# A change to a kernel

A Trainium2 kernel in raw Bass. Each change is traced through the code before it is run; then its result is given, and at the end why.

## The inputs

From the reference program:

~~~python
kernel_name = 'mk_macaron_d1_jaxref_r4_0ed17a'
~~~

The reference program's inputs, by name, type and shape:

~~~text
L0_attn_x: float32 [4, 1024, 512]
L0_attn_W_in: float32 [2048, 512]
L0_attn_conv_w: float32 [1024, 4]
L0_attn_conv_b: float32 [1024]
L0_attn_Wx: float32 [160, 1024]
L0_attn_dt_ln_w: float32 [128]
L0_attn_b_ln_w: float32 [16]
L0_attn_c_ln_w: float32 [16]
L0_attn_Wdt: float32 [1024, 128]
L0_attn_dt_bias: float32 [1024]
L0_attn_A: float32 [1024, 16]
L0_attn_D: float32 [1024]
L0_attn_Wout: float32 [512, 1024]
L0_ffn_gate_w: float32 [1408, 512]
L0_ffn_up_w: float32 [1408, 512]
L0_ffn_down_w: float32 [512, 1408]
L0_ffn_gate_s: float32 [1408]
L0_ffn_up_s: float32 [1408]
L0_ffn_down_s: float32 [512]
~~~

## The kernel

This version passes the check below. Parts that the changes do not touch are left out, as marked.

~~~python
from contextlib import ExitStack
import numpy as np
import concourse.bass as bass
from concourse import mybir
P = 128
TC = 512
NCH = 8
H = 512
NI = 8
N = 16
J = 11
R = 128
HALO = 3
SLOTS = 3
LO = "pool"
DWELL = 12.0
LAG = 3
T0 = "act"
DSUB = "pool"
TADD = "pool"
PMUL = "dve"
NT = 2
RANK = {"z": {}, "l": dict(pe=0, act=0, dve=0, pool=0), "c": dict(act=1, dve=1, pool=1),
        "m": dict(pe=1, act=1, dve=1, pool=1), "d": dict(act=2, dve=2, pool=2),
        "t": dict(pe=0, dve=3, act=3), "s": dict(act=4, dve=4, pool=4)}
GU, DN, WIN, WO = 0, 2 * J, 3 * J, 3 * J + 16
NPIECE = 3 * J + 16 + 8
EPS = 1e-5
F32 = mybir.dt.float32
F32R = mybir.dt.float32r
ALU = mybir.AluOpType
ACT = mybir.ActivationFunctionType
C_GS, C_US, C_DS, C_CW, C_CB, C_DTB, C_D, C_A = 0, 11, 22, 26, 58, 66, 74, 82
C_TLN = 210
NCONST = 211
class Counter:
    def __init__(self, handle):
        self.handle = handle
        self.n = 0
    def up(self, by):
        self.n += by
        return (self, self.n)
def span(eng, n, block):
    if eng == "pe":
        return 0.107 if block else max(n, 64) / 2400.0
    if eng == "act":
        return 0.22 + n / 1200.0
    if eng == "dve":
        return 0.12 + n / 960.0
    return 0.12 + n / 460.0
class Thread:
    def __init__(self, rank, streams, counter, name, engines):
        self.rank = rank
        self.streams = streams
        self.c = {e: counter(f"{name}_{e}") for e in engines}
    def put(self, eng, key, waits, fn, sem, time, table=None):
        waits = [w for w in waits if w is not None]
        self.streams.setdefault((eng, key), (self.rank, []))[1].append((waits, fn, sem, time, table))
    def op(self, eng, fn, *waits, n=TC, table=None):
        done = self.c[eng].up(1)
        self.put(eng, id(self), waits, fn, (self.c[eng], 1), span(eng, n, False), table)
        return done
    def matmul(self, fn, *waits, n=TC, block=False, last=False):
        done = self.c["pe"].up(1) if last else None
        self.put("pe", id(self), waits, fn, (self.c["pe"], 1) if last else None, span("pe", n, block))
        return done
    def dma(self, counter, out, in_, *waits):
        done = counter.up(16)
        size = 4
        for d in out.shape:
            size *= d
        self.put("sp", id(counter), waits, lambda e: e.dma_start(out, in_), (counter, 16), size / 370e3)
        return done
# ... lines 74 to 77 left out
    table = [None]
    switched = [0.0]
    dma = [0.0]
# ... lines 81 to 137 left out
def play(eng, items, passed):
    for waits, fn, sem, _ in items:
        for counter, value in waits:
            if passed.get(counter, 0) < value:
                passed[counter] = value
                eng.wait_ge(counter.handle, value)
        ins = fn(eng)
        if sem is not None:
            ins.then_inc(sem[0].handle, sem[1])
def macaron(nc, x_in, wp_in, wx_in, wdt_in, const_in, lnw_in, ds_in, ident_in, out):
    ctx = ExitStack()
    with ctx:
        def sb(name, shape, dt=F32):
            return ctx.enter_context(nc.sbuf_tensor(name, shape, dt))
        counters = []
        def counter(name):
            counters.append(Counter(ctx.enter_context(nc.semaphore(name))))
            return counters[-1]
        def dram(name, shape, dt=F32):
            return nc.dram_tensor(name, shape, dt).ap()
        wsp = dram("wsp", [NPIECE, P, 2, 512])
        xn_d = [dram(f"xn{s}_d", [NCH * TC, H]) for s in range(3)]
        x2_d = dram("x2_d", [NCH * TC, H])
        x3_d = dram("x3_d", [NCH * TC, H])
        u_d = dram("u_d", [NCH, NI, P, TC])
        sg_d = dram("sg_d", [NCH, NI, P, TC])
        xd_d = dram("xd_d", [NCH, NI, P, TC])
        dl_d = dram("dl_d", [NCH, NI, P, TC])
        du_d = dram("du_d", [NCH, NI, P, TC])
# ... lines 167 to 169 left out
        wxs = sb("wxs", [P, 2, NI, R + 2 * N], F32R)
        wdts = sb("wdts", [P, 2, NI * P], F32R)
        xnb = sb("xnb", [P, 4, H])
# ... lines 173 to 177 left out
        tb = sb("tb", [P, 8, TC])
        hb = sb("hb", [P, 2, TC + 4])
        ssb = sb("ssb", [P, 4, R + 2 * N])
        ssq = sb("ssq", [P, 4, 3])
        rr = sb("rr", [P, 4, 3])
        bn = sb("bn", [P, 4, 32])
        bT = sb("bT", [P, P])
        st = sb("st", [P, 4, 6])
        mv = sb("mv", [P, 4, 2])
        ve = sb("ve", [P, 4])
        rs = sb("rs", [P, 4])
        mhalf = sb("mhalf", [P, 12])
        hsave = sb("hsave", [P, NI, 4])
        cst = sb("cst", [P, NCONST])
        csh = sb("csh", [P, 11 + 11 + 4 + 40])
        lnw = sb("lnw", [P, 2 * N])
        ident = sb("ident", [P, P])
        losum = sb("losum", [P, WIN])
        lored = sb("lored", [P, 4])
        flag = sb("flag", [1, 1])
        tsn = sb("tsn", [P, TC])
        sp3 = sb("sp3", [P, 3, TC])
        dls = sb("dls", [P, 4, TC])
        dus = sb("dus", [P, 4, TC])
        bring = sb("bring", [P, 2, TC])
        sbuf = sb("sbuf", [P, 3, 4, TC])
        acc = sb("acc", [P, 4, 512])
        dsb = sb("dsb", [P, H])
        carry = sb("carry", [P, N, NI])
        cT = sb("cT", [P, 4, 4, N])
        pm = [ctx.enter_context(nc.psum_tensor(f"pm{i}", [P, 512], F32)) for i in range(6 - NT)]
        pa = [ctx.enter_context(nc.psum_tensor(f"pa{i}", [P, 512], F32)) for i in range(2)]
        pt = [ctx.enter_context(nc.psum_tensor(f"pt{i}", [P, 512], F32)) for i in range(NT)]
        streams = {}
        ENG = ("act", "dve", "pool", "pe")
        Z = Thread(RANK["z"], streams, counter, "z", ENG)
        M = Thread(RANK["m"], streams, counter, "m", ENG)
        L = Thread(RANK["l"], streams, counter, "l", ENG)
        D = Thread(RANK["d"], streams, counter, "d", ENG)
        S = Thread(RANK["s"], streams, counter, "s", ENG)
        T = Thread(RANK["t"], streams, counter, "t", ENG)
        C = Thread(RANK["c"], streams, counter, "c", ENG)
        threads = (Z, M, L, D, S, T, C)
        def ld(name, n=1):
            return [counter(f"{name}{i}") for i in range(n)]
        l_const, l_w, l_wst = ld("l_const"), ld("l_w", SLOTS), ld("l_wst", 4)
        l_xn, l_x, st_x, st_xn = ld("l_xn")[0], ld("l_x")[0], ld("st_x")[0], ld("st_xn")[0]
        st_u, st_g, st_dl, l_u = ld("st_u", 2), ld("st_g", 2), ld("st_dl")[0], ld("l_u", 2)
        st_b, l_y, l_g = ld("st_b")[0], ld("l_y", 4), ld("l_g", 3)
        l_dl, l_du, l_b, st_y = ld("l_dl", 4), ld("l_du", 4), ld("l_b", 2), ld("st_y", 2)
        st_xd, l_xd, l_ud, st_du = ld("st_xd", 3), ld("l_xd")[0], ld("l_ud")[0], ld("st_du")[0]
        stores = []
        def col(i, n=1):
            return cst[:, i:i + n]
        H_GS, H_US, H_DS, H_CW, H_CB = 0, 11, 22, 26, 58
        hc = lambda i: csh[:, i:i + 1]
        c0 = l_const[0]
        for dst, src in ((cst[:, :], const_in), (ident[:, :], ident_in),
                         (lnw[:, :], lnw_in.broadcast_to([P, 2 * N])), (dsb[:, :], ds_in.broadcast_to([P, H]))):
            t_const = Z.dma(c0, dst, src)
        t_half = Z.op("pool", lambda e: e.memset(mhalf[:, :], -0.5))
        t_bn0 = Z.op("pool", lambda e: e.memset(bn[:, :, :], 0.0))
        t_h1 = Z.op("dve", lambda e: e.tensor_scalar(csh[:, 0:11], col(C_GS, 11), 0.5, None, ALU.mult), t_const)
        Z.op("dve", lambda e: e.tensor_tensor(csh[:, 11:22], csh[:, 0:11], col(C_US, 11), ALU.mult), t_h1)
        t_dsb = Z.op("dve", lambda e: e.tensor_scalar(dsb[:, :], dsb[:, :], 0.5, None, ALU.mult))
        t_csh = Z.op("dve", lambda e: e.tensor_scalar(csh[:, 22:66], col(C_DS, 44), 0.5, None, ALU.mult))
        stage_w = tb[:, :, :].rearrange("p a n -> p (a n)")
        t_wx = Z.dma(ld("l_wx")[0], stage_w[:, 0:NI * 160], wx_in)
        t_wd = Z.dma(ld("l_wd")[0], stage_w[:, 2048:3072], wdt_in)
        t_wd2 = Z.op("dve", lambda e: e.tensor_scalar(stage_w[:, 2048:3072], stage_w[:, 2048:3072],
                                                      col(C_TLN), None, ALU.mult), t_wd)
        wxv = wxs[:, :, :, :].rearrange("p a k n -> p a (k n)")
        t_a = Z.op("act", lambda e: e.activation(wxv[:, 0, :], stage_w[:, 0:NI * 160], ACT.Copy), t_wx)
        t_b = Z.op("act", lambda e: e.activation(wdts[:, 0, :], stage_w[:, 2048:3072], ACT.Copy), t_wd2)
        t_wxsplit = Z.op("dve", lambda e: e.tensor_tensor(wxv[:, 1, :], stage_w[:, 0:NI * 160], wxv[:, 0, :],
                                              ALU.subtract), t_a)
        t_wsplit = Z.op("dve", lambda e: e.tensor_tensor(wdts[:, 1, :], stage_w[:, 2048:3072],
                                                         wdts[:, 0, :], ALU.subtract), t_b)
        raw_free, part_free, piece_ready = [None] * 4, [()] * 4, {}
        l_raw, st_p, st_q = ld("l_raw", 4), ld("st_p", 4), ld("st_q", 4)
        parts = sbuf[:, 1:3, :, :].rearrange("p a (b c) n -> p (a b) c n", c=2)
        def split_pieces(lo, hi, first):
            raw_tok = {}
            def load_raw(n):
                raw_tok[n] = Z.dma(l_raw[n % 4], sbuf[:, 0, n % 4, :], wp_in[n], raw_free[n % 4])
            for n in range(lo, min(lo + 3, hi)):
                load_raw(n)
            t_sum = None
            for n in range(lo, hi):
                r = n % 4
                if n + 3 < hi:
                    load_raw(n + 3)
                t_hi = Z.op("act", lambda e, r=r: e.activation(
                    parts[:, r, 0, :].bitcast(F32R), sbuf[:, 0, r, :], ACT.Copy), raw_tok[n], *part_free[r])
                if first:
                    t_sum = Z.op("dve", lambda e, r=r, n=n: e.scalar_tensor_tensor(
                        parts[:, r, 1, :], sbuf[:, 0, r, :], 1.0, parts[:, r, 0, :],
                        ALU.mult, ALU.not_equal, accum_out=losum[:, n:n + 1]), t_hi)
                    t_lo = t_sum
                else:
                    t_lo = Z.op("dve", lambda e, r=r: e.tensor_tensor(
                        parts[:, r, 1, :].bitcast(F32R), sbuf[:, 0, r, :], parts[:, r, 0, :].bitcast(F32R),
                        ALU.subtract), t_hi)
                raw_free[r] = t_lo
                if first:
                    t_hs = Z.dma(st_p[r], wsp[n, :, 0, :], parts[:, r, 0, :], t_hi)
                    piece_ready[n] = t_hs
                    part_free[r] = (t_hs, t_sum)
                else:
                    t_s = piece_ready[n] = Z.dma(st_q[r], wsp[n], parts[:, r, :, :], t_lo)
                    part_free[r] = (t_s,)
            return t_sum
        t_sum = split_pieces(0, WIN, True)
        t = Z.op("dve", lambda e: e.tensor_reduce(lored[:, 0:1], losum[:, :], mybir.AxisListType.X, ALU.add),
                 t_sum, n=WIN)
        t = Z.op("dve", lambda e: e.tensor_scalar(lored[:, 1:2], lored[:, 0:1], 0.0, None, ALU.is_gt), t, n=1)
        t_one = Z.op("pool", lambda e: e.memset(lored[:, 2:3], 1.0), n=1)
        t = Z.matmul(lambda e: e.matmul(pm[0][0:1, 0:1], lored[:, 1:2], lored[:, 2:3], start=True, stop=True),
                     t, t_one, n=1, last=True)
        t_flag = Z.op("dve", lambda e: e.tensor_copy(flag[:, :], pm[0][0:1, 0:1]), t, n=1)
        def build(light):
# ... lines 299 to 302 left out
            def ring_load():
                k = ring_pos[0]
                if k < len(plan):
                    ring_pos[0] += 1
                    s = k % SLOTS
                    n, form = plan[k]
                    if form == "both":
                        dst, src, w = wring[:, s, :, :], wsp[n], (piece_ready[n],)
                    elif form == "pair":
                        dst = wring[:, s, :, :]
                        src, w = wsp[n:n + 2, :, 0, :].rearrange("a p n -> p a n"), (piece_ready[n], piece_ready[n + 1])
                    else:
                        dst, src, w = wring[:, s, 0, :], wsp[n, :, 0, :], (piece_ready[n],)
                    ring_tok[k] = M.dma(l_w[s], dst.bitcast(F32), src, t_slot_free[s], *w)
            def piece(n):
                k = ring_pos[1]
                assert plan[k][0] == n, (k, plan[k], n)
                while ring_pos[0] < min(k + SLOTS, len(plan)):
                    if ring_pos[0] >= SLOTS and ring_pos[0] - SLOTS >= k:
                        break
                    ring_load()
                ring_pos[1] += 1
                return k % SLOTS, ring_tok[k]
            def release(slot, tok):
                t_slot_free[slot] = tok
            bank_n = [0]
            bank_free = [()] * (6 - NT)
            def bank():
                b = bank_n[0] % (6 - NT)
                bank_n[0] += 1
                return b, bank_free[b]
            PARTS = ((0, 0), (0, 1), (1, 0))
            HALF = ((0, 0), (0, 1))
            def mm(b, lhs, rhs, nk, n, waits, pairs=PARTS):
                total = len(pairs) * nk
                i = 0
                for pw, px in pairs:
                    for k in range(nk):
                        i += 1
                        f = lambda e, pw=pw, px=px, k=k, first=(i == 1), end=(i == total): e.matmul(
                            pm[b][:, 0:n], lhs(pw, k), rhs(px, k), start=first, stop=end)
                        t = M.matmul(f, *(waits if i == 1 else ()), n=n, last=(i == total))
                return t
            def turn(b, blocks, waits):
                for i, (dst, src) in enumerate(blocks):
                    f = lambda e, dst=dst, src=src: e.matmul(dst, src, ident[:, :], is_transpose=True,
                                                             start=True, stop=True)
                    w = tuple(waits) if i == 0 else ()
                    t = M.matmul(f, *w, block=True, last=(i == len(blocks) - 1))
                return t
            free = {"tb0": (t_wxsplit, t_wsplit), "tb4": (t_wxsplit, t_wsplit)}
            def freed(name):
                return free.get(name, ())
            def split(b_or_src, hi, lo, t_src, hi_eng="act", lo_eng="dve", waits=()):
                t_hi = M.op(hi_eng, lambda e: e.activation(hi, b_or_src, ACT.Copy), t_src, *waits)
                t_lo = M.op(lo_eng, lambda e: e.tensor_tensor(lo, b_or_src, hi, ALU.subtract), t_hi)
                return t_hi, t_lo
            def load_xn(s, c, ready):
                src = xn_d[s][c * TC:(c + 1) * TC, :].rearrange("(t p) h -> p t h", p=P)
                return M.dma(l_xn, xnb[:, :, :], src, *freed("xnb"), *ready)
            def make_xT(t_in):
                toks = []
                for k in range(4):
                    b, w = bank()
                    t = turn(b, [(pm[b][:, t * P:(t + 1) * P], xnb[:, t, k * P:(k + 1) * P])
                                 for t in range(4)], (t_in, *w))
                    t_hi, t_lo = split(pm[b][:, :], xT[:, 0, k, :], xT[:, 1, k, :], t, waits=freed("xT"))
                    bank_free[b] = (t_hi, t_lo)
                    toks += [t_hi, t_lo]
                free["xnb"] = (t,)
                return tuple(toks[-2:])
            ln_out = {}
            x_ready = {}
            def stats(tt, t_x):
                t = L.op("dve", lambda e: e.bn_stats(st[:, tt, :], tb[:, 4 + tt, :]), t_x)
                return L.op("dve", lambda e: e.bn_aggr(mv[:, tt, :], st[:, tt, :]), t, n=16)
            def normalise(s, c, t_mv):
                t = L.op("dve", lambda e: e.tensor_scalar(ve[:, :], mv[:, :, 1], EPS, None, ALU.add), t_mv, n=16)
                t = L.op("pool", lambda e: e.tensor_tensor(rs[:, :], ve[:, :], mhalf[:, 0:4], ALU.pow), t, n=900)
                for tt in range(4):
                    t_xn = L.op("dve", lambda e, tt=tt: e.tensor_scalar(
                        tb[:, tt, :], tb[:, 4 + tt, :], mv[:, tt, 0:1], rs[:, tt:tt + 1],
                        ALU.subtract, ALU.mult), t, *freed("tb0"), n=TC // 2)
                dst = xn_d[s][c * TC:(c + 1) * TC, :].rearrange("(t p) h -> p t h", p=P)
                ln_out[s, c] = L.dma(st_xn, dst, tb[:, 0:4, :], t_xn)
                free["tb0"] = (ln_out[s, c],)
                free["tb4"] = free.get("tb4", ()) + (t_xn,)
            def pre_norm(c):
                t = M.dma(l_x, tb[:, 4:8, :], x_in[c * TC:(c + 1) * TC, :].rearrange("(t p) h -> p t h", p=P),
                          *freed("tb4"))
                for tt in range(4):
                    t_mv = stats(tt, t)
                free["tb4"] = ()
                normalise(0, c, t_mv)
            def tail(nk, first_piece, scale, t_act, x_src, x_dst, s, c, last_out=False):
                t_x = M.dma(l_x, tb[:, 4:8, :], x_src[c * TC:(c + 1) * TC, :].rearrange("(t p) h -> p t h", p=P),
                            *freed("tb4"), *x_ready.get((id(x_src), c), ()))
                one = light and nk == J
                pairs = HALF if one else PARTS
                banks = [bank() for tt in range(4)]
                for k in range(nk):
                    half = k % 2 if one else 0
                    if half == 0:
                        slot, t_w = piece(first_piece + k)
                    for tt in range(4):
                        b, w = banks[tt]
                        for pw, px in pairs:
                            i, end = (pw, px) == (0, 0), (pw, px) == pairs[-1]
                            f = lambda e, b=b, pw=pw + half, px=px, k=k, tt=tt, slot=slot, start=(i and k == 0), stop=(end and k == nk - 1): e.matmul(
                                pm[b][:, :], act[:, px, k, tt * P:(tt + 1) * P], wring[:, slot, pw, :],
                                start=start, stop=stop)
                            ws = ((t_w, *t_act[k]) if i and tt == 0 else ()) + (tuple(w) if i and k == 0 else ())
                            last = end and (tt == 3 or k == nk - 1)
                            t = M.matmul(f, *ws, last=last)
                            if last and k == nk - 1:
                                banks[tt] = (b, t)
                    if half == 1 or not one or k == nk - 1:
                        release(slot, t)
                free["act"] = (t,)
                for tt in range(4):
                    b, t = banks[tt]
                    if scale is None:
                        t_o = M.op("dve", lambda e, b=b, tt=tt: e.tensor_tensor(
                            tb[:, tt, :], pm[b][:, :], dsb[:, :], ALU.mult), t, *freed("tb0"))
                        t_r = M.op(TADD, lambda e, tt=tt: e.tensor_tensor(
                            tb[:, 4 + tt, :], tb[:, tt, :], tb[:, 4 + tt, :], ALU.add), t_o, t_x)
                    else:
                        t_r = t_o = M.op("dve", lambda e, b=b, tt=tt: e.scalar_tensor_tensor(
                            tb[:, 4 + tt, :], pm[b][:, :], scale, tb[:, 4 + tt, :], ALU.mult, ALU.add), t, t_x)
                    bank_free[b] = (t_o,)
                    if not last_out:
                        t_mv = stats(tt, t_r)
                if scale is None:
                    free["tb0"] = (t_r,)
                t_s = M.dma(st_x, x_dst[c * TC:(c + 1) * TC, :].rearrange("(t p) h -> p t h", p=P),
                            tb[:, 4:8, :], t_r)
                x_ready[id(x_dst), c] = (t_s,)
                free["tb4"] = (t_s,)
                if last_out:
                    stores.append(t_s)
                else:
                    normalise(s, c, t_mv)
            def ffn(first, c):
                s_in, s_out = (0, 1) if first else (2, None)
                t_xT = make_xT(xn_tok.pop((s_in, c)))
                prefetch()
                a_tok = []
                for j in range(J):
                    r, q = j % 3, j % 2
                    slot, t_w = piece(GU + 2 * j)
                    b, w = bank()
                    t = gemm(b, slot, t_w, w, t_xT, 0 if light else None)
                    t_th = M.op("act", lambda e, b=b, q=q, j=j: e.activation(
                        th[:, q, :], pm[b][:, :], ACT.Tanh, scale=hc(H_GS + j)), t, *freed(("th", q)), table="tanh")
                    t_a = M.op("dve", lambda e, b=b, r=r, q=q: e.scalar_tensor_tensor(
                        aa[:, r, :], th[:, q, :], 1.0, pm[b][:, :], ALU.add, ALU.mult), t_th, *freed(("aa", r)))
                    free["th", q] = (t_a,)
                    bank_free[b] = (t_a,)
                    if not light:
                        slot, t_w = piece(GU + 2 * j + 1)
                    b, w = bank()
                    t = gemm(b, slot, t_w, w, t_xT, 1 if light else None)
                    t_h = M.op("dve", lambda e, b=b, r=r, j=j: e.scalar_tensor_tensor(
                        hd[:, r, :], aa[:, r, :], hc(H_US + j), pm[b][:, :], ALU.mult, ALU.mult),
                        t, t_a, *freed(("hd", r)))
                    free["aa", r] = (t_h,)
                    bank_free[b] = (t_h,)
                    t_hi, t_lo = split(hd[:, r, :], act[:, 0, j, :], act[:, 1, j, :], t_h, lo_eng=LO, waits=freed("act"))
                    free["hd", r] = (t_hi, t_lo)
                    a_tok.append((t_hi, t_lo))
                free["xT"] = (t,)
                if first:
                    tail(J, DN, None, a_tok, x_in, x2_d, 1, c)
                else:
                    tail(J, DN, None, a_tok, x3_d, out, None, c, last_out=True)
            def gemm(b, slot, t_w, w, t_xT, half=None):
                t = mm(b, lambda p, k: wring[:, slot, p if half is None else half, k * P:(k + 1) * P],
                       lambda p, k: xT[:, p, k, :], 4, TC, (t_w, *w, *t_xT), PARTS if half is None else HALF)
                if half != 0:
                    release(slot, t)
                return t
# ... lines 484 to 486 left out
            def prep_in(c):
# ... lines 488 to 491 left out
                for i in range(NI):
# ... lines 493 to 531 left out
                    t_g = M.op("dve", lambda e, b=b, r=r: e.scalar_tensor_tensor(
                        hd[:, 2, :], th[:, 1, :], 1.0, pm[b][:, :], ALU.add, ALU.mult), t_th, *freed(("hd", 2)))
                    free["th", 1] = (t_g,)
                    bank_free[b] = (t_g,)
                    t_st = M.dma(st_g[1], sg_d[c, i], hd[:, 2, :], t_g)
                    g_tok.append(t_st)
                    free["hd", 2] = (t_st,)
                free["xT"] = (t,)
                for tt in range(4):
                    b, w = bank()
                    t = mm(b, lambda p, k, tt=tt: act[:, p, k, tt * P:(tt + 1) * P],
                           lambda p, k: wxs[:, p, k, :], NI, R + 2 * N, (*w, t_hi, t_lo))
                    t_s = M.op("act", lambda e, b=b, tt=tt: e.activation(
                        ssb[:, tt, :], pm[b][:, 0:R + 2 * N], ACT.Copy), t, *freed("ssb"), n=160)
                    t_q = None
                    for a, (lo, hi_) in enumerate(((0, R), (R, R + N), (R + N, R + 2 * N))):
                        t_q = M.op("act", lambda e, b=b, tt=tt, a=a, lo=lo, hi_=hi_: e.activation(
                            pm[b][:, lo:hi_], pm[b][:, lo:hi_], ACT.Square,
                            accum_out=ssq[:, tt, a:a + 1]), t_s, *freed("ssq"), n=150)
                    bank_free[b] = (t_q,)
                free["act"] = (t,)
                t1 = L.op("dve", lambda e: e.tensor_scalar(rr[:, :, 0:1], ssq[:, :, 0:1], 1.0 / R, EPS,
                                                           ALU.mult, ALU.add), t_q, *freed("rr"), n=4)
                t2 = L.op("dve", lambda e: e.tensor_scalar(rr[:, :, 1:3], ssq[:, :, 1:3], 1.0 / N, EPS,
                                                           ALU.mult, ALU.add), t_q, n=8)
                free["ssq"] = (t2,)
                t_rr = L.op("pool", lambda e: e.tensor_tensor(
                    rr[:, :, :].rearrange("p a b -> p (a b)"), rr[:, :, :].rearrange("p a b -> p (a b)"),
                    mhalf[:, :], ALU.pow), t1, t2, n=900)
                for tt in range(4):
                    L.op("dve", lambda e, tt=tt: e.tensor_scalar(
                        tsn[:, tt * P:(tt + 1) * P], ssb[:, tt, 0:R], rr[:, tt, 0:1], None, ALU.mult),
                        t_rr, *freed("tsn"), n=R)
                    L.op("dve", lambda e, tt=tt: e.scalar_tensor_tensor(
                        bn[:, tt, 0:N], ssb[:, tt, R:R + N], rr[:, tt, 1:2], lnw[:, 0:N], ALU.mult, ALU.mult),
                        *freed("bn"), n=N)
                    t_ct = L.op("dve", lambda e, tt=tt: e.scalar_tensor_tensor(
                        cT[:, c % 4, tt, :], ssb[:, tt, R + N:R + 2 * N], rr[:, tt, 2:3], lnw[:, N:2 * N],
                        ALU.mult, ALU.mult), *cT_free.get(c % 4, ()), n=N)
                free["rr"] = free["ssb"] = (t_ct,)
                halves[c] = (t_ct, u_tok)
                post_ready[c] = (u_tok, g_tok)
            def prep_dt(c):
                t_ct, u_tok = halves.pop(c)
                b, w = bank()
                t = turn(b, [(pm[b][:, tt * P:(tt + 1) * P], tsn[:, tt * P:(tt + 1) * P]) for tt in range(4)],
                         (t_ct, *w))
                free["tsn"] = (t,)
                t_hi, t_lo = split(pm[b][:, :], act[:, 0, NI, :], act[:, 1, NI, :], t, waits=freed("act"))
                bank_free[b] = (t_hi, t_lo)
                b, w = bank()
                t = turn(b, [(pm[b][:, 0:P], bn[:, :, :].rearrange("p a b -> p (a b)"))], w)
                free["bn"] = (t,)
                t_bt = M.op("act", lambda e, b=b: e.activation(bT[:, :], pm[b][:, 0:P], ACT.Copy),
                            t, *freed("bT"), n=P)
                bank_free[b] = (t_bt,)
                for tt in range(4):
                    t_bs = M.dma(st_b, b_d[c, :, tt * P:(tt + 1) * P], bT[32 * tt:32 * tt + N, :], t_bt)
                free["bT"] = (t_bs,)
                x_tok = []
                for i in range(NI):
                    r = i % 3
                    b, w = bank()
                    t = mm(b, lambda p, k, i=i: wdts[:, p, i * P:(i + 1) * P], lambda p, k: act[:, p, NI, :],
                           1, TC, (*w, t_hi, t_lo))
                    t_x = M.op("act", lambda e, b=b, r=r, i=i: e.activation(
                        hd[:, r, :], pm[b][:, :], ACT.Identity, bias=col(C_DTB + i)), t, *freed(("hd", r)))
                    bank_free[b] = (t_x,)
                    t_st = M.dma(st_xd[r], xd_d[c, i], hd[:, r, :], t_x)
                    x_tok.append(t_st)
                    free["hd", r] = (t_st,)
                free["act"] = free["act"] + (t,)
                X_, E_, W_ = (sp3[:, a, :] for a in range(3))
                d_tok = []
                for i in range(NI):
                    t_x = D.dma(l_xd, X_, xd_d[c, i], x_tok[i], *freed("spX"))
                    t_e = D.op("act", lambda e: e.activation(E_, X_, ACT.Abs), t_x, *freed("spE"))
                    t_e = D.op("act", lambda e: e.activation(E_, E_, ACT.Exp, scale=-1.0), t_e)
                    t_w = D.op("act", lambda e: e.activation(W_, E_, ACT.Identity, bias=1.0), t_e, *freed("spW"))
                    t_q = D.op("dve", lambda e: e.scalar_tensor_tensor(
                        W_, W_, 1.0, E_, ALU.subtract, ALU.subtract), t_w)
                    t_l = D.op("act", lambda e: e.activation(E_, E_, ACT.Ln, bias=1.0), t_q, table="ln")
                    t_l = D.op(DSUB, lambda e: e.tensor_tensor(E_, E_, W_, ALU.subtract), t_l)
                    t_u = D.dma(l_ud, W_, u_d[c, i], u_tok[i], t_l)
                    t_d = D.op("dve", lambda e: e.scalar_tensor_tensor(
                        X_, X_, 0.0, E_, ALU.max, ALU.add), t_l)
                    free["spE"] = (t_d,)
                    t_du = D.op("pool", lambda e: e.tensor_tensor(W_, X_, W_, ALU.mult), t_d, t_u)
                    t_s1 = D.dma(st_dl, dl_d[c, i], X_, t_d)
                    t_s2 = D.dma(st_du, du_d[c, i], W_, t_du)
                    free["spX"] = (t_s1, t_du)
                    free["spW"] = (t_s2,)
                    d_tok.append((t_s1, t_s2))
                scan_ready[c] = (d_tok, t_bs, t_ct)
            def post(c):
                u_tok, g_tok = post_ready[c]
                y_tok = y_ready[c]
                a_tok = []
                for i in range(NI):
                    r, q, v = i % 3, i % 2, i % 4
                    w0 = freed("tb0") if i < 4 else ()
                    ysl = tb[:, v, :].rearrange("p (t n) -> p t n", t=4)
                    t_y = M.dma(l_y[v], ysl, y_d[c * TC:(c + 1) * TC, i * P:(i + 1) * P].rearrange(
                        "(t p) n -> p t n", p=P), y_tok[i // 4], *w0, *freed(("yb", v)))
                    t_u = M.dma(l_u[q], th[:, q, :], u_d[c, i], u_tok[i], *freed(("th", q)))
                    t_g = M.dma(l_g[r], aa[:, r, :], sg_d[c, i], g_tok[i], *freed(("aa", r)))
                    b, w = bank()
                    t = turn(b, [(pm[b][:, tt * P:(tt + 1) * P], ysl[:, tt, :]) for tt in range(4)], (t_y, *w))
                    free["yb", v] = (t,)
                    t_m = M.op("dve", lambda e, b=b, q=q, r=r, i=i: e.scalar_tensor_tensor(
                        hd[:, r, :], th[:, q, :], col(C_D + i), pm[b][:, :], ALU.mult, ALU.add),
                        t, t_u, *freed(("hd", r)))
                    bank_free[b] = (t_m,)
                    free["th", q] = (t_m,)
                    t_h = M.op(PMUL, lambda e, r=r: e.tensor_tensor(
                        hd[:, r, :], hd[:, r, :], aa[:, r, :], ALU.mult), t_m, t_g)
                    free["aa", r] = (t_h,)
                    t_hi, t_lo = split(hd[:, r, :], act[:, 0, i, :], act[:, 1, i, :], t_h, lo_eng=LO, waits=freed("act"))
                    free["hd", r] = (t_hi, t_lo)
                    a_tok.append((t_hi, t_lo))
                free["tb0"] = freed("tb0") + (t,)
                for v in range(4):
                    free["yb", v] = ()
                tail(NI, WO, 0.5, a_tok, x2_d, x3_d, 2, c)
# ... lines 656 to 658 left out
            def sf(name):
                return sfree.get(name, ())
# ... lines 661 to 663 left out
            def scan(c):
# ... lines 665 to 668 left out
                def load_d(ig, k):
                    dl_tok[ig, k] = S.dma(l_dl[k], dls[:, k, :], dl_d[c, 4 * ig + k], d_tok[4 * ig + k][0],
                                          *sf(("dl", k)))
                def load_u(ig, k):
                    du_tok[ig, k] = S.dma(l_du[k], dus[:, k, :], du_d[c, 4 * ig + k], d_tok[4 * ig + k][1],
                                          *sf("du"))
                def load_b(g):
                    s2 = (g0 + g) % 2
                    b_tok[g] = S.dma(l_b[s2], bring[:, s2, :], b_d[c, g % N:g % N + 1, :].broadcast_to([P, TC]),
                                     t_b, *sf(("b", s2)))
# ... lines 679 to 682 left out
                for g in range(2 * N):
# ... lines 684 to 720 left out
                    for tt in range(4):
# ... lines 722 to 738 left out
                        t_a = T.op(T0 if n == 0 else "dve", f, t_t, t_ct, *w)
                        sfree["accw", ig, tt] = (t_a,)
                        sfree["pt", pb] = (t_a,)
                    sfree["sb", s3] = (t_t, t_c)
                    if n == N - 1:
                        t_s = T.dma(st_y[ig], y_d[c * TC:(c + 1) * TC, ig * 512:(ig + 1) * 512].rearrange(
                            "(t p) n -> p t n", p=P), acc[:, :, :], t_a)
                        sfree["acc"] = (t_s,)
                        y_ready.setdefault(c, []).append(t_s)
                cT_free[c % 4] = (t_a,)
                turn_no[0] += 2 * N
            hs_tok = [None] * NI
            xn_tok = {}
            order = []
            for c in range(NCH + LAG):
                m = [("ffn1", c), ("post", c - LAG), ("prep_in", c), ("ffn2", c - LAG), ("prep_dt", c)]
                order += [(kind, k) for kind, k in m if 0 <= k < NCH]
            for kind, c in order:
                if kind[:3] == "ffn":
                    if light:
                        plan.extend((GU + 2 * j, "pair") for j in range(J))
# ... lines 760 to 769 left out
            KIND = dict(ffn1=0, prep_in=1, ffn2=2)
            want = [(KIND[k], c) for k, c in order if k in KIND]
            def prefetch():
                at[0] += 1
                if at[0] < len(want) and want[at[0]] in ln_out:
                    xn_tok[want[at[0]]] = load_xn(*want[at[0]], (ln_out[want[at[0]]],))
            def need_xn(key):
                if key not in xn_tok:
                    xn_tok[key] = load_xn(*key, (ln_out[key],))
            for c in range(NCH):
                pre_norm(c)
            if not light:
                split_pieces(0, WIN, False)
            split_pieces(WIN, NPIECE, False)
            for i in range(3):
                sfree["sb", i] = tuple(t for p in part_free for t in p)
            stage = dict(ffn1=lambda c: ffn(True, c), ffn2=lambda c: ffn(False, c), prep_in=prep_in,
                         prep_dt=prep_dt, post=post)
            for kind, c in order:
                if kind == "post":
                    scan(c)
                if kind in KIND:
                    need_xn((KIND[kind], c))
                stage[kind](c)
        split_at = {c: c.n for c in counters}
        setup_order = merge(streams, {})
        ready0, raw0, part0 = dict(piece_ready), list(raw_free), list(part_free)
        orders = {}
        for light in (True, False):
            for c in counters:
                c.n = split_at[c]
            piece_ready.clear()
            piece_ready.update(ready0)
            raw_free[:] = raw0
# ... lines 804 to 827 left out
        def _(e):
            run(e, "sp")
        @block.scalar
        def _(e):
            run(e, "act")
        @block.vector
        def _(e):
            run(e, "dve")
        @block.gpsimd
        def _(e):
            run(e, "pool")
        @block.tensor
        def _(e):
            run(e, "pe")
def _cols(v, n):
    return np.ascontiguousarray(np.asarray(v).reshape(n, P).T)
def _pieces(w, rows, kk):
    return np.asarray(w).reshape(rows, P, kk, P).transpose(0, 3, 2, 1).reshape(rows, P, kk * P)
def kernel(**inputs):
# ... lines 847 to 868 left out
    args = [nc.dram_tensor(k, v.shape, mybir.dt.from_np(v.dtype), kind="ExternalInput").ap()
            for k, v in arrays.items()]
    out = nc.dram_tensor("out", [NCH * TC, H], F32, kind="ExternalOutput").ap()
# ... lines 872 to 875 left out
~~~

## The check

Each version is built for the chip and then run in the instruction-level simulator with its race detector on. The run must end, and the outputs must be finite and agree with the reference within bounds. A version can fail by a data race, a semaphore race, a deadlock, NaN or inf, wrong values, a read of memory that it has not written, or a refusal by the build. The simulator fills memory that was never written with NaN and refuses most reads of bytes that still belong to an earlier tile.

## Change 1, to the kernel above

~~~diff
--- before.py
+++ after.py
@@ -17,7 +17,7 @@
 LAG = 3
 T0 = "act"
 DSUB = "pool"
-TADD = "pool"
+TADD = "dve"
 PMUL = "dve"
 NT = 2
 RANK = {"z": {}, "l": dict(pe=0, act=0, dve=0, pool=0), "c": dict(act=1, dve=1, pool=1),
@@ -195,8 +195,7 @@
         losum = sb("losum", [P, WIN])
         lored = sb("lored", [P, 4])
         flag = sb("flag", [1, 1])
-        tsn = sb("tsn", [P, TC])
-        sp3 = sb("sp3", [P, 3, TC])
+        sp3 = sb("sp3", [P, 5, TC])
         dls = sb("dls", [P, 4, TC])
         dus = sb("dus", [P, 4, TC])
         bring = sb("bring", [P, 2, TC])
@@ -222,10 +221,10 @@
             return [counter(f"{name}{i}") for i in range(n)]
         l_const, l_w, l_wst = ld("l_const"), ld("l_w", SLOTS), ld("l_wst", 4)
         l_xn, l_x, st_x, st_xn = ld("l_xn")[0], ld("l_x")[0], ld("st_x")[0], ld("st_xn")[0]
-        st_u, st_g, st_dl, l_u = ld("st_u", 2), ld("st_g", 2), ld("st_dl")[0], ld("l_u", 2)
+        st_u, st_g, st_dl, l_u = ld("st_u", 2), ld("st_g", 2), ld("st_dl", 2), ld("l_u", 2)
         st_b, l_y, l_g = ld("st_b")[0], ld("l_y", 4), ld("l_g", 3)
         l_dl, l_du, l_b, st_y = ld("l_dl", 4), ld("l_du", 4), ld("l_b", 2), ld("st_y", 2)
-        st_xd, l_xd, l_ud, st_du = ld("st_xd", 3), ld("l_xd")[0], ld("l_ud")[0], ld("st_du")[0]
+        st_xd, l_xd, l_ud, st_du = ld("st_xd", 3), ld("l_xd", 2), ld("l_ud", 2), ld("st_du", 2)
         stores = []
         def col(i, n=1):
             return cst[:, i:i + n]
@@ -241,18 +240,46 @@
         Z.op("dve", lambda e: e.tensor_tensor(csh[:, 11:22], csh[:, 0:11], col(C_US, 11), ALU.mult), t_h1)
         t_dsb = Z.op("dve", lambda e: e.tensor_scalar(dsb[:, :], dsb[:, :], 0.5, None, ALU.mult))
         t_csh = Z.op("dve", lambda e: e.tensor_scalar(csh[:, 22:66], col(C_DS, 44), 0.5, None, ALU.mult))
-        stage_w = tb[:, :, :].rearrange("p a n -> p (a n)")
-        t_wx = Z.dma(ld("l_wx")[0], stage_w[:, 0:NI * 160], wx_in)
-        t_wd = Z.dma(ld("l_wd")[0], stage_w[:, 2048:3072], wdt_in)
-        t_wd2 = Z.op("dve", lambda e: e.tensor_scalar(stage_w[:, 2048:3072], stage_w[:, 2048:3072],
-                                                      col(C_TLN), None, ALU.mult), t_wd)
-        wxv = wxs[:, :, :, :].rearrange("p a k n -> p a (k n)")
-        t_a = Z.op("act", lambda e: e.activation(wxv[:, 0, :], stage_w[:, 0:NI * 160], ACT.Copy), t_wx)
-        t_b = Z.op("act", lambda e: e.activation(wdts[:, 0, :], stage_w[:, 2048:3072], ACT.Copy), t_wd2)
-        t_wxsplit = Z.op("dve", lambda e: e.tensor_tensor(wxv[:, 1, :], stage_w[:, 0:NI * 160], wxv[:, 0, :],
-                                              ALU.subtract), t_a)
-        t_wsplit = Z.op("dve", lambda e: e.tensor_tensor(wdts[:, 1, :], stage_w[:, 2048:3072],
-                                                         wdts[:, 0, :], ALU.subtract), t_b)
+        def stats(tt, t_x):
+            t = L.op("dve", lambda e: e.bn_stats(st[:, tt, :], tb[:, 4 + tt, :]), t_x)
+            return L.op("dve", lambda e: e.bn_aggr(mv[:, tt, :], st[:, tt, :]), t, n=16)
+        def normalise(free, ln_out, s, c, t_mv):
+            t = L.op("dve", lambda e: e.tensor_scalar(ve[:, :], mv[:, :, 1], EPS, None, ALU.add), t_mv, n=16)
+            t = L.op("pool", lambda e: e.tensor_tensor(rs[:, :], ve[:, :], mhalf[:, 0:4], ALU.pow), t, n=900)
+            for tt in range(4):
+                t_xn = L.op("dve", lambda e, tt=tt: e.tensor_scalar(
+                    tb[:, tt, :], tb[:, 4 + tt, :], mv[:, tt, 0:1], rs[:, tt:tt + 1],
+                    ALU.subtract, ALU.mult), t, *free.get("tb0", ()), n=TC // 2)
+            dst = xn_d[s][c * TC:(c + 1) * TC, :].rearrange("(t p) h -> p t h", p=P)
+            ln_out[s, c] = L.dma(st_xn, dst, tb[:, 0:4, :], t_xn)
+            free["tb0"] = (ln_out[s, c],)
+            free["tb4"] = free.get("tb4", ()) + (t_xn,)
+        def pre_norm(free, ln_out, c):
+            t = M.dma(l_x, tb[:, 4:8, :], x_in[c * TC:(c + 1) * TC, :].rearrange("(t p) h -> p t h", p=P),
+                      *free.get("tb4", ()))
+            for tt in range(4):
+                t_mv = stats(tt, t)
+            free["tb4"] = ()
+            normalise(free, ln_out, 0, c, t_mv)
+        first_free, first_ln = {}, {}
+        pre_norm(first_free, first_ln, 0)
+        l_wx, l_wd = ld("l_wx", 2), ld("l_wd")[0]
+        def split_small():
+            wxv = wxs[:, :, :, :].rearrange("p a k n -> p a (k n)")
+            m = NI * (R + 2 * N) // 2
+            for a, buf in enumerate((dls, dus)):
+                stage = buf[:, :, :].rearrange("p a n -> p (a n)")[:, 0:m]
+                t = Z.dma(l_wx[a], stage, wx_in[:, a * m:(a + 1) * m])
+                t = Z.op("act", lambda e, a=a, stage=stage: e.activation(
+                    wxv[:, 0, a * m:(a + 1) * m], stage, ACT.Copy), t, n=m)
+                t = Z.op("dve", lambda e, a=a, stage=stage: e.tensor_tensor(
+                    wxv[:, 1, a * m:(a + 1) * m], stage, wxv[:, 0, a * m:(a + 1) * m], ALU.subtract), t, n=m)
+            stage_d = acc[:, 0:2, :].rearrange("p a n -> p (a n)")
+            t = Z.dma(l_wd, stage_d, wdt_in)
+            t = Z.op("dve", lambda e: e.tensor_scalar(stage_d, stage_d, col(C_TLN), None, ALU.mult), t, n=2 * TC)
+            t = Z.op("act", lambda e: e.activation(wdts[:, 0, :], stage_d, ACT.Copy), t, n=2 * TC)
+            return Z.op("dve", lambda e: e.tensor_tensor(wdts[:, 1, :], stage_d, wdts[:, 0, :], ALU.subtract),
+                        t, n=2 * TC)
         raw_free, part_free, piece_ready = [None] * 4, [()] * 4, {}
         l_raw, st_p, st_q = ld("l_raw", 4), ld("st_p", 4), ld("st_q", 4)
         parts = sbuf[:, 1:3, :, :].rearrange("p a (b c) n -> p (a b) c n", c=2)
@@ -280,8 +307,7 @@
                         ALU.subtract), t_hi)
                 raw_free[r] = t_lo
                 if first:
-                    t_hs = Z.dma(st_p[r], wsp[n, :, 0, :], parts[:, r, 0, :], t_hi)
-                    piece_ready[n] = t_hs
+                    t_hs = piece_ready[n] = Z.dma(st_p[r], wsp[n, :, 0, :], parts[:, r, 0, :], t_hi)
                     part_free[r] = (t_hs, t_sum)
                 else:
                     t_s = piece_ready[n] = Z.dma(st_q[r], wsp[n], parts[:, r, :, :], t_lo)
@@ -310,7 +336,8 @@
                         dst, src, w = wring[:, s, :, :], wsp[n], (piece_ready[n],)
                     elif form == "pair":
                         dst = wring[:, s, :, :]
-                        src, w = wsp[n:n + 2, :, 0, :].rearrange("a p n -> p a n"), (piece_ready[n], piece_ready[n + 1])
+                        src = wsp[n:n + 2, :, 0, :].rearrange("a p n -> p a n")
+                        w = piece_ready[n], piece_ready[n + 1]
                     else:
                         dst, src, w = wring[:, s, 0, :], wsp[n, :, 0, :], (piece_ready[n],)
                     ring_tok[k] = M.dma(l_w[s], dst.bitcast(F32), src, t_slot_free[s], *w)
@@ -350,7 +377,7 @@
                     w = tuple(waits) if i == 0 else ()
                     t = M.matmul(f, *w, block=True, last=(i == len(blocks) - 1))
                 return t
-            free = {"tb0": (t_wxsplit, t_wsplit), "tb4": (t_wxsplit, t_wsplit)}
+            free = {}
             def freed(name):
                 return free.get(name, ())
             def split(b_or_src, hi, lo, t_src, hi_eng="act", lo_eng="dve", waits=()):
@@ -360,40 +387,20 @@
             def load_xn(s, c, ready):
                 src = xn_d[s][c * TC:(c + 1) * TC, :].rearrange("(t p) h -> p t h", p=P)
                 return M.dma(l_xn, xnb[:, :, :], src, *freed("xnb"), *ready)
-            def make_xT(t_in):
+            def make_xT(t_in, src=xnb):
                 toks = []
                 for k in range(4):
                     b, w = bank()
-                    t = turn(b, [(pm[b][:, t * P:(t + 1) * P], xnb[:, t, k * P:(k + 1) * P])
+                    t = turn(b, [(pm[b][:, t * P:(t + 1) * P], src[:, t, k * P:(k + 1) * P])
                                  for t in range(4)], (t_in, *w))
                     t_hi, t_lo = split(pm[b][:, :], xT[:, 0, k, :], xT[:, 1, k, :], t, waits=freed("xT"))
                     bank_free[b] = (t_hi, t_lo)
                     toks += [t_hi, t_lo]
                 free["xnb"] = (t,)
                 return tuple(toks[-2:])
-            ln_out = {}
+            ln_out = dict(first_ln)
             x_ready = {}
-            def stats(tt, t_x):
-                t = L.op("dve", lambda e: e.bn_stats(st[:, tt, :], tb[:, 4 + tt, :]), t_x)
-                return L.op("dve", lambda e: e.bn_aggr(mv[:, tt, :], st[:, tt, :]), t, n=16)
-            def normalise(s, c, t_mv):
-                t = L.op("dve", lambda e: e.tensor_scalar(ve[:, :], mv[:, :, 1], EPS, None, ALU.add), t_mv, n=16)
-                t = L.op("pool", lambda e: e.tensor_tensor(rs[:, :], ve[:, :], mhalf[:, 0:4], ALU.pow), t, n=900)
-                for tt in range(4):
-                    t_xn = L.op("dve", lambda e, tt=tt: e.tensor_scalar(
-                        tb[:, tt, :], tb[:, 4 + tt, :], mv[:, tt, 0:1], rs[:, tt:tt + 1],
-                        ALU.subtract, ALU.mult), t, *freed("tb0"), n=TC // 2)
-                dst = xn_d[s][c * TC:(c + 1) * TC, :].rearrange("(t p) h -> p t h", p=P)
-                ln_out[s, c] = L.dma(st_xn, dst, tb[:, 0:4, :], t_xn)
-                free["tb0"] = (ln_out[s, c],)
-                free["tb4"] = free.get("tb4", ()) + (t_xn,)
-            def pre_norm(c):
-                t = M.dma(l_x, tb[:, 4:8, :], x_in[c * TC:(c + 1) * TC, :].rearrange("(t p) h -> p t h", p=P),
-                          *freed("tb4"))
-                for tt in range(4):
-                    t_mv = stats(tt, t)
-                free["tb4"] = ()
-                normalise(0, c, t_mv)
+            free.update(first_free)
             def tail(nk, first_piece, scale, t_act, x_src, x_dst, s, c, last_out=False):
                 t_x = M.dma(l_x, tb[:, 4:8, :], x_src[c * TC:(c + 1) * TC, :].rearrange("(t p) h -> p t h", p=P),
                             *freed("tb4"), *x_ready.get((id(x_src), c), ()))
@@ -441,7 +448,7 @@
                 if last_out:
                     stores.append(t_s)
                 else:
-                    normalise(s, c, t_mv)
+                    normalise(free, ln_out, s, c, t_mv)
             def ffn(first, c):
                 s_in, s_out = (0, 1) if first else (2, None)
                 t_xT = make_xT(xn_tok.pop((s_in, c)))
@@ -540,7 +547,7 @@
                 for tt in range(4):
                     b, w = bank()
                     t = mm(b, lambda p, k, tt=tt: act[:, p, k, tt * P:(tt + 1) * P],
-                           lambda p, k: wxs[:, p, k, :], NI, R + 2 * N, (*w, t_hi, t_lo))
+                           lambda p, k: wxs[:, p, k, :], NI, R + 2 * N, (*w, t_hi, t_lo, t_small[0]))
                     t_s = M.op("act", lambda e, b=b, tt=tt: e.activation(
                         ssb[:, tt, :], pm[b][:, 0:R + 2 * N], ACT.Copy), t, *freed("ssb"), n=160)
                     t_q = None
@@ -560,23 +567,22 @@
                     mhalf[:, :], ALU.pow), t1, t2, n=900)
                 for tt in range(4):
                     L.op("dve", lambda e, tt=tt: e.tensor_scalar(
-                        tsn[:, tt * P:(tt + 1) * P], ssb[:, tt, 0:R], rr[:, tt, 0:1], None, ALU.mult),
-                        t_rr, *freed("tsn"), n=R)
+                        ssb[:, tt, 0:R], ssb[:, tt, 0:R], rr[:, tt, 0:1], None, ALU.mult), t_rr, n=R)
                     L.op("dve", lambda e, tt=tt: e.scalar_tensor_tensor(
                         bn[:, tt, 0:N], ssb[:, tt, R:R + N], rr[:, tt, 1:2], lnw[:, 0:N], ALU.mult, ALU.mult),
                         *freed("bn"), n=N)
                     t_ct = L.op("dve", lambda e, tt=tt: e.scalar_tensor_tensor(
                         cT[:, c % 4, tt, :], ssb[:, tt, R + N:R + 2 * N], rr[:, tt, 2:3], lnw[:, N:2 * N],
                         ALU.mult, ALU.mult), *cT_free.get(c % 4, ()), n=N)
-                free["rr"] = free["ssb"] = (t_ct,)
+                free["rr"] = (t_ct,)
                 halves[c] = (t_ct, u_tok)
                 post_ready[c] = (u_tok, g_tok)
             def prep_dt(c):
                 t_ct, u_tok = halves.pop(c)
                 b, w = bank()
-                t = turn(b, [(pm[b][:, tt * P:(tt + 1) * P], tsn[:, tt * P:(tt + 1) * P]) for tt in range(4)],
+                t = turn(b, [(pm[b][:, tt * P:(tt + 1) * P], ssb[:, tt, 0:R]) for tt in range(4)],
                          (t_ct, *w))
-                free["tsn"] = (t,)
+                free["ssb"] = (t,)
                 t_hi, t_lo = split(pm[b][:, :], act[:, 0, NI, :], act[:, 1, NI, :], t, waits=freed("act"))
                 bank_free[b] = (t_hi, t_lo)
                 b, w = bank()
@@ -601,26 +607,27 @@
                     x_tok.append(t_st)
                     free["hd", r] = (t_st,)
                 free["act"] = free["act"] + (t,)
-                X_, E_, W_ = (sp3[:, a, :] for a in range(3))
                 d_tok = []
                 for i in range(NI):
-                    t_x = D.dma(l_xd, X_, xd_d[c, i], x_tok[i], *freed("spX"))
-                    t_e = D.op("act", lambda e: e.activation(E_, X_, ACT.Abs), t_x, *freed("spE"))
-                    t_e = D.op("act", lambda e: e.activation(E_, E_, ACT.Exp, scale=-1.0), t_e)
-                    t_w = D.op("act", lambda e: e.activation(W_, E_, ACT.Identity, bias=1.0), t_e, *freed("spW"))
-                    t_q = D.op("dve", lambda e: e.scalar_tensor_tensor(
+                    v = i % 2
+                    X_, E_, W_ = sp3[:, v, :], sp3[:, 4, :], sp3[:, 2 + v, :]
+                    t_x = D.dma(l_xd[v], X_, xd_d[c, i], x_tok[i], *freed(("spX", v)))
+                    t_e = D.op("act", lambda e, X_=X_, E_=E_, W_=W_: e.activation(E_, X_, ACT.Abs), t_x, *freed("spE"))
+                    t_e = D.op("act", lambda e, X_=X_, E_=E_, W_=W_: e.activation(E_, E_, ACT.Exp, scale=-1.0), t_e)
+                    t_w = D.op("act", lambda e, X_=X_, E_=E_, W_=W_: e.activation(W_, E_, ACT.Identity, bias=1.0), t_e, *freed(("spW", v)))
+                    t_q = D.op("dve", lambda e, X_=X_, E_=E_, W_=W_: e.scalar_tensor_tensor(
                         W_, W_, 1.0, E_, ALU.subtract, ALU.subtract), t_w)
-                    t_l = D.op("act", lambda e: e.activation(E_, E_, ACT.Ln, bias=1.0), t_q, table="ln")
-                    t_l = D.op(DSUB, lambda e: e.tensor_tensor(E_, E_, W_, ALU.subtract), t_l)
-                    t_u = D.dma(l_ud, W_, u_d[c, i], u_tok[i], t_l)
-                    t_d = D.op("dve", lambda e: e.scalar_tensor_tensor(
+                    t_l = D.op("act", lambda e, X_=X_, E_=E_, W_=W_: e.activation(E_, E_, ACT.Ln, bias=1.0), t_q, table="ln")
+                    t_l = D.op(DSUB, lambda e, X_=X_, E_=E_, W_=W_: e.tensor_tensor(E_, E_, W_, ALU.subtract), t_l)
+                    t_u = D.dma(l_ud[v], W_, u_d[c, i], u_tok[i], t_l)
+                    t_d = D.op("dve", lambda e, X_=X_, E_=E_, W_=W_: e.scalar_tensor_tensor(
                         X_, X_, 0.0, E_, ALU.max, ALU.add), t_l)
                     free["spE"] = (t_d,)
-                    t_du = D.op("pool", lambda e: e.tensor_tensor(W_, X_, W_, ALU.mult), t_d, t_u)
-                    t_s1 = D.dma(st_dl, dl_d[c, i], X_, t_d)
-                    t_s2 = D.dma(st_du, du_d[c, i], W_, t_du)
-                    free["spX"] = (t_s1, t_du)
-                    free["spW"] = (t_s2,)
+                    t_du = D.op("pool", lambda e, X_=X_, E_=E_, W_=W_: e.tensor_tensor(W_, X_, W_, ALU.mult), t_d, t_u)
+                    t_s1 = D.dma(st_dl[v], dl_d[c, i], X_, t_d)
+                    t_s2 = D.dma(st_du[v], du_d[c, i], W_, t_du)
+                    free["spX", v] = (t_s1, t_du)
+                    free["spW", v] = (t_s2,)
                     d_tok.append((t_s1, t_s2))
                 scan_ready[c] = (d_tok, t_bs, t_ct)
             def post(c):
@@ -748,6 +755,7 @@
                 cT_free[c % 4] = (t_a,)
                 turn_no[0] += 2 * N
             hs_tok = [None] * NI
+            t_small = [None]
             xn_tok = {}
             order = []
             for c in range(NCH + LAG):
@@ -776,11 +784,14 @@
             def need_xn(key):
                 if key not in xn_tok:
                     xn_tok[key] = load_xn(*key, (ln_out[key],))
-            for c in range(NCH):
-                pre_norm(c)
             if not light:
                 split_pieces(0, WIN, False)
-            split_pieces(WIN, NPIECE, False)
+            split_pieces(WIN, WO, False)
+            t_small[0] = split_small()
+            sfree["du"] = sfree["acc"] = (t_small[0],)
+            for k in range(4):
+                sfree["dl", k] = (t_small[0],)
+            split_pieces(WO, NPIECE, False)
             for i in range(3):
                 sfree["sb", i] = tuple(t for p in part_free for t in p)
             stage = dict(ffn1=lambda c: ffn(True, c), ffn2=lambda c: ffn(False, c), prep_in=prep_in,
@@ -788,6 +799,8 @@
             for kind, c in order:
                 if kind == "post":
                     scan(c)
+                if kind == "prep_in" and c + 1 < NCH:
+                    pre_norm(free, ln_out, c + 1)
                 if kind in KIND:
                     need_xn((KIND[kind], c))
                 stage[kind](c)
~~~

### Trace

1. The hunks, in order.
- `TADD` goes from pool to dve.
- `tsn` goes and `sp3` grows to five slots.
- `st_dl`, `l_xd`, `l_ud` and `st_du` become pairs.
- The staging of wx/wdt through `tb` goes. `stats`, `normalise` and `pre_norm` move out of `build`. `pre_norm(first_free, first_ln, 0)` runs in setup, and `split_small` stages through `dls`, `dus` and `acc`.
- `t_hs`/`w` are reworded.
- `free` starts empty, then takes `first_free`. `make_xT` gains `src`. `normalise` gets explicit dictionaries.
- The wxs matmul waits for `t_small[0]`.
- `ssb` is scaled in place and transposed in place of `tsn`.
- The softplus loop uses X and W by `v = i % 2`, with one E.
- `split_pieces` is cut at WO, and `sfree` is seeded. `pre_norm(c + 1)` runs before `prep_in(c)`.

2. `TADD`. The add reads `tb[:, tt]`, written by `t_o`, and waits for `t_o` and `t_x`. Both operands are SBUF fp32, which VectorE may take. The store waits for the last `t_r`; its M dve counter covers the three adds before it. Closed.

3. Space. `sp3` gains 4096 bytes and `tsn` gives back 2048, so growth is 2048. Printed buffers sum to 120124 bytes: wxs 10240, wdts 8192, xnb 8192, tb 16384, hb 4128, ssb 2560, sp3 10240, dls and dus 16384, bring 4096, sbuf 24576, acc 8192, dsb 2048, carry 512, cT 1024, small ones 3356. The shapes of act, xT, wring, th, aa and hd are left out. Their indexing suggests 45056 + 16384 + 12288 + 4096 + 6144 + 6144 = 90112, giving 210236 against about 208 KiB, or about 212,800. The Trainium skill's SBUF page gives about 208 KiB usable. That leaves about 2,600 bytes, an estimate only because of the unseen lines.

4. Semaphores. The printed list comes to 92: 28 thread counters and 64 others. The core has 256, of which some are reserved. Closed.

5. Setup `pre_norm(0)`. Its load fills `tb[:, 4:8]` with no earlier user, since the staging is gone. `bn_stats` waits for it, `bn_aggr` for `bn_stats`, `ve` for `t_mv`, and pow for `ve`. The four normalising ops wait for pow, and the store waits for the last. `first_free` becomes tb0 = (store,), tb4 = (t_xn,). Each build copies these, and both counter resets use `split_at`, taken after setup. Closed for `tb`.

6. Does pow read `mhalf` after `t_half` wrote it? Nothing waits for `t_half`. The old pow came after the setup, where dve had waited for `t_flag`'s matmul, itself behind `t_one` on pool, so a semaphore chain existed. Now pow in setup waits only for `ve`, whose chain is load and dve. What remains is pool queue order, with the memset ready at once and pow behind a DMA and nine dve steps; the body of `merge` is left out. The Trainium skill's GPSIMD page says core k begins instruction N+1 when it ends its share of N, and the danger is a read of partitions another core wrote. Here `mhalf[:, :]` is written and `mhalf[:, 0:4]` read on the same partitions, so the same core does both. That page closes the hardware hazard; whether the detector credits it is not shown. This stays a residual risk.

7. Did other readers lean on waits of the removed staging block? ACT reads `csh` in Tanh; formerly ACT waited for `t_wd2`. Now from piece 4 `t_hi` waits for `part_free`, holding `t_sum` on the Z dve counter, later than `t_csh`. The same wait covers `cst`, because dve waited for `t_const`. On dve, `dsb` is covered because dve then waits for `t_hi` of that piece. Closed.

8. `split_small`. m = 8·160/2 = 640 floats, inside the 2048 of `dls` or `dus`. `l_wx[0]` and `l_wx[1]` each take one load of 16; `l_wd` likewise. ACT waits for the load, and the dve subtraction for ACT. For wdt: load, dve scale, ACT copy, dve subtract, chained by `t`. The returned Z dve token covers the earlier dve ops. `prep_in(0)` passes `t_small[0]` to the first wxs matmul, and `prep_dt(0)` follows on the same PE thread, so `wdts` is ready too.

9. Do scan loads overwrite the staging too early? `load_d` waits for `sf(("dl", k))` and `load_u` for `sf("du")`, both seeded with `t_small[0]`. For `acc` the key is seeded; the reader's `w` is in left-out lines of `scan`.

10. The cut at WO = 49. Pieces 33..48 then 49..56. `load_raw(49)` waits for `raw_free[1]`, set by piece 45; 50 and 51 wait for pieces 46 and 47. `load_raw(52)` waits for `raw_free[0]`, piece 48. Same-slot loads stay ordered on `l_raw[n % 4]`. Closed.

11. `ssb`. The scaling waits for `t_rr`, itself behind the Squares, which follow the ssb copies. The transposes wait for `t_ct`, last on dve, and set `free["ssb"]`. The next `prep_in` comes after this `prep_dt` in `order`, so its ACT copies wait for the transposes, which transitively follow the dve reads. The slice is [128, 128] in rows of 160. Closed.

12. Softplus. Trip 0 uses slots 0, 2; trip 1 uses 1, 3; trip 7 uses 1, 3; E is slot 4. Trip 2's X load waits for `("spX", 0)` = (t_s1, t_du); its W write waits for `("spW", 0)`. Abs waits for the previous `t_d`, the last reader of E. The u load waits for `t_l`, the last reader of W. Default arguments freeze slices. On `l_ud[0]`, trip 2's load follows trip 0's through t_s2 → t_du → t_u; `l_xd`, `st_dl` and `st_du` have matching chains. A wait can be met only by its own increments. Closed.

13. `pre_norm(c + 1)`. After `tail` of ffn1 c, tb4 = (t_s, t_xn), so the load waits for store and normalisation; after `post(c - 3)` the same. tb0 then holds the store token or post's last transpose as well. `st_xn` stores are serial through tb0, and `l_x` loads through tb4. For c = 0, `ln_out[0, 1]` exists before `ffn1(1)`; for c = 7 none is emitted. `mv` and `rs` reuse follows a load that waited for `t_xn`. `prefetch` tests membership in `ln_out`, and `need_xn` supplies the rest. Every wait names an earlier emission, so no cycle appears.

14. Weighing. No certain fault was found. The riskiest new access is setup's pow reading `mhalf`, closed by same-core Pool order rather than a semaphore; next come the space estimate and the unseen `acc` wait, which the line `sfree["du"] = sfree["acc"] = (t_small[0],)` is meant to serve. The forecast is a pass, with a data race on `mhalf` as the chief alternative.

Verdict before the run: it passes the check (chance of passing: 69 in 100).

### Result

The version failed with a data race.

~~~text
RaceCondition: Single-core race (core 0)
READ(mhalf) without proper synchronization with prior op WRITE(mhalf) which is Pool instruction #5, but this READ is only synchronized with Pool instructions through #4.
Prior Instruction I-37061 :  PL Memset out=[dt.float32@mhalf_set:[[12, 128], [1, 12]]] mode=Const constant=3204448256  update:S[z_pool]++1
Current Instruction I-37065 :  PL TensorTensor wait:S[l_dve]>=9 out=[dt.float32@rs_set:[[4, 128], [1, 4]]] in=[dt.float32@ve_set:[[4, 128], [1, 4]], dt.float32@mhalf_set:[[12, 128], [1, 4]]] op=AluOpType.pow  update:S[l_pool]++1
~~~

## Trying a fix

Step 6 found this fault. The write is `t_half`'s memset, Pool instruction #5 on `z_pool`; the reader is `normalise`'s pow, whose only wait is `l_dve` >= 9 (eight statistics and `ve`), leaving synchronization at #4. The pow must also wait for `t_half`.

~~~diff
--- before.py
+++ after.py
@@ -246,5 +246,5 @@
         def normalise(free, ln_out, s, c, t_mv):
             t = L.op("dve", lambda e: e.tensor_scalar(ve[:, :], mv[:, :, 1], EPS, None, ALU.add), t_mv, n=16)
-            t = L.op("pool", lambda e: e.tensor_tensor(rs[:, :], ve[:, :], mhalf[:, 0:4], ALU.pow), t, n=900)
+            t = L.op("pool", lambda e: e.tensor_tensor(rs[:, :], ve[:, :], mhalf[:, 0:4], ALU.pow), t, t_half, n=900)
             for tt in range(4):
                 t_xn = L.op("dve", lambda e, tt=tt: e.tensor_scalar(
~~~

The setup pow now waits for `z_pool` >= 1, which the memset raises on completion. The memset waits for nothing, so no cycle forms. Later readers, including the `rr` pow, follow this wait on the same thread and engine. No buffer or semaphore is added. The later `t_bn0` increment follows `t_half`'s in Pool order. The risk left is a fault that this early stop hid, chiefly the `acc` waits in left-out lines of `scan`; a pass is likelier. Chance of passing: 85 in 100.

The patched version passed the check.

The run confirms that the pow's wait for `t_half` removes the race, and that the `acc` waits in left-out lines of `scan`, the forecast's chief worry, do not fail this check; the patched version was not run on a chip. The patch cures the fault. It gives up only the pow's freedom to start before the memset completes, an order that this check demands of the read, and keeps the whole change. The wait need not stand on the pow itself: a wait for `t_half` on the `ve` step, whose count the pow already awaits, would also give a semaphore path from the memset to the read.

## Why change 1 failed

The rule that decides comes from the message: Pool queue order does not count as synchronisation, so the read needs a semaphore path from the memset. Before the change the pow ran in `build`, where dve had likely already passed `t_flag`, whose matmul waits for `t_one`, a later `z_pool` count. Harm on a chip is unclear: both accesses cover 128 partitions, so each core reads what it wrote itself.

The trace in hindsight. Step 6 found the exact pair, noted "Nothing waits for `t_half`", and traced the lost chain through `t_one`. It then went wrong at "That page closes the hardware hazard"; its next clause, that the detector's view is not shown, was true. The page's warning about different cores was turned into a promise for the same core. Step 14 repeated this as "closed by same-core Pool order rather than a semaphore".

The check includes a race detector, and `Z` and `L` use different counters, with no wait joining them before the pow. That made a race the better forecast, although the detector's rule on Pool order was not printed before the run.

Step 5 holds as limited to `tb`. Step 13's "Every wait names an earlier emission" concerns deadlock only and could not help here. Its remark that `tb0` may still hold post's last transpose is inexact: `normalise` in post's `tail` leaves only the store's token there. That does no harm, since the normalising ops before that store waited for the transpose. The patched version passed with the space and the `acc` seeding, the other doubts of step 14, left as they were.

To carry over. When a first use moves ahead of the waits that ordered it transitively, check that a semaphore path still leads to it from each input's writer, including constants memset on the same Pool queue, and add a wait where none does. Pool issue order is not a substitute in this check.
